# A change to a kernel

A Trainium2 kernel in Tile for eight cores. Each change is traced through the code before it is run; then its result is given, and at the end why.

## The inputs

From the reference program:

~~~python
kernel_name = 'mk_xattn_ffn_d1_seqx_r4_6b7252'
~~~

The reference program's inputs, by name, type and shape, before any split over the cores:

~~~text
x: bfloat16 [2, 512, 1024]
ctx_4096: bfloat16 [2, 1024, 1024]
L0_xattn_x1_scale: bfloat16 [1]
L0_xattn_x1_zp: bfloat16 [1]
L0_xattn_x2_scale: bfloat16 [1]
L0_xattn_x2_zp: bfloat16 [1]
L0_ffn_gate_w: bfloat16 [8, 1024]
L0_ffn_base_w: bfloat16 [1024, 1024]
L0_ffn_base_b: bfloat16 [1024]
L0_ffn_lora_A: bfloat16 [8, 16, 1024]
L0_ffn_lora_B: bfloat16 [8, 1024, 16]
~~~

## The kernel

This version passes the check below.

~~~python
from concourse import bass, mybir
from concourse.libnrt import PhysicalAddress, get_dma_mask_from_physical, logical_to_physical_core_id
from concourse.masks import make_identity
F32 = mybir.dt.float32
BF16 = mybir.dt.bfloat16
F16 = mybir.dt.float16
ALU = mybir.AluOpType
AF = mybir.ActivationFunctionType
ET = mybir.EngineType
P = 128
D = 1024
E = 8
R = 16
EPS = 1e-5
OFF = 1024.0
HALF = 512
Q = 256
AG = R + 1
QR = 32
NS = (QR + AG, QR, QR, QR)
def input_shard_spec():
    return {
        "x": ("core_a", ("core_b", "hbm"), None),
        "ctx_4096": ("core_a", None, None),
    }
def _phys(logical, arm):
    return logical_to_physical_core_id(logical % 128, arm.node_id_4, trn_type="TRN2")
def kernel(tc, ins, outs):
    nc = tc.nc
    out = outs[0][:, :, :].flatten_outer_dims()
    x = ins["x"][:, :, :].flatten_outer_dims()
    ctx = ins["ctx_4096"][:, :, :].flatten_outer_dims()
    W = ins["L0_ffn_base_w"][:, :]
    Bv = ins["L0_ffn_base_b"]
    A = ins["L0_ffn_lora_A"][:, :, :]
    LB, G = ins["L0_ffn_lora_B"][:, :, :], ins["L0_ffn_gate_w"][:, :]
    sc = [ins[f"L0_xattn_{n}"] for n in ("x1_scale", "x1_zp", "x2_scale", "x2_zp")]
    v, s, g, pe, sy = nc.vector, nc.scalar, nc.gpsimd, nc.tensor, nc.sync
    with (
        tc.sbuf_pool(name="const", bufs=1) as cp,
        tc.sbuf_pool(name="work", bufs=1) as wp,
        tc.psum_pool(name="pst", bufs=3) as pst,
        tc.psum_pool(name="psm", bufs=1) as psm,
    ):
        def col(nm, n=1, dt=F32):
            return cp.tile([P, n], dt, name=nm)
        ev = [wp.tile([P, 8, 8, n], BF16, name=f"ev{i}") for i, n in enumerate(NS)]
        res = [wp.tile([P, 8, Q], BF16, name=f"res{q}") for q in range(4)]
        mine = [wp.tile([P, Q], BF16, name=f"mine{q}") for q in range(4)]
        scal = col("scal", 4, BF16)
        idh = cp.tile([P, P], F16, name="idh")
        def load_scal(eng, i):
            eng.dma_start(scal[:, i : i + 1], sc[i][:].rearrange("(a b) -> a b", b=1).broadcast_to([P, 1]))
        with tc.manual_schedule():
            for i in (2, 3):
                load_scal(g, i)
            make_identity(nc, idh[:])
        with (
            tc.manual_schedule(),
            tc.collective(
                replica_groups=[list(range(8))],
                shared_outs=[t[:] for t in ev + res],
                sems=14,
            ) as cc,
        ):
            xt = wp.tile([P, D], BF16, name="xt")
            cv = ctx.rearrange("(h p j) n -> p h j n", h=2, j=4)
            ct = [wp.tile([P, 2, D], BF16, name=f"ct{c}") for c in range(4)]
            ws = wp.tile([P, D], BF16, name="ws")
            ag = wp.tile([AG, D], BF16, name="ag")
            bvt = wp.tile([2, D], BF16, name="bvt")
            lbt = wp.tile([64, E, 256], BF16, name="lbt")
            for h in range(2):
                sy.dma_start(xt[:, h * HALF : (h + 1) * HALF], x[:, h * HALF : (h + 1) * HALF])
            for i in (0, 1):
                load_scal(s, i)
            for j in range(2):
                s.dma_start(ct[0][:, j], cv[:, 0, j, :])
            pid = nc.sync.partition_id()
            Wv = W.rearrange("(q r i) d -> q r i d", q=4, i=QR)
            sy.dma_start(ws[:], Wv[:, bass.ds(pid, 1)].rearrange("q r i d -> q (r i) d"))
            sy.dma_start(ag[0:R, :], A[bass.ds(pid, 1)].rearrange("e r d -> (e r) d"))
            sy.dma_start(ag[R:, :], G[bass.ds(pid, 1), :])
            for j in range(2, 8):
                sy.dma_start(ct[j // 2][:, j % 2], cv[:, j // 4, j % 4, :])
            sy.dma_start(lbt[:], LB.rearrange("e (p j) r -> p e (j r)", j=16))
            sy.dma_start(bvt[:], Bv[:].rearrange("(a b) -> a b", a=1).broadcast_to([2, D]))
            zt = cp.tile([P, HALF], BF16, name="zt")
            v.memset(zt[:], 0.0)
            nhalf = col("nhalf")
            v.memset(nhalf[:], -0.5)
            onesc = col("onesc", 1, F16)
            v.memset(onesc[:], 1.0)
            onesr = cp.tile([2, P], BF16, name="onesr")
            v.memset(onesr[:], 1.0)
            warm = col("warm")
            s.activation(warm[:], nhalf[:], AF.Sigmoid)
            idb = cp.tile([P, P], BF16, name="idb")
            dummy = psm.tile([P, HALF], F32, name="o1")
            def keep_warm(n):
                for _ in range(n):
                    pe.matmul(dummy[:], zt[:, 0:P], zt[:], start=True, stop=True)
            keep_warm(11)
            st1 = cp.tile([P, 2, 6], F32, name="st1")
            for h in range(2):
                v.bn_stats(st1[:, h, :], xt[:, h * HALF : (h + 1) * HALF])
            mv1 = col("mv1", 2)
            v.bn_aggr(mv1[:], st1[:])
            rstd1 = col("rstd1")
            ve1 = col("ve1")
            v.tensor_scalar(ve1[:], mv1[:, 1:2], EPS, None, op0=ALU.add)
            g.tensor_tensor(rstd1[:], ve1[:], nhalf[:], op=ALU.pow)
            v.tensor_copy(idb[:], idh[:])
            sf = col("sf", 4)
            rs = col("rs", 4)
            zo = col("zo", 4)
            def prep(i):
                v.tensor_copy(sf[:, i : i + 2], scal[:, i : i + 2])
                v.reciprocal(rs[:, i : i + 1], sf[:, i : i + 1])
                v.tensor_scalar(zo[:, i + 1 : i + 2], sf[:, i + 1 : i + 2], OFF, None, op0=ALU.add)
            prep(0)
            nz1 = col("nz1")
            v.tensor_scalar(nz1[:], zo[:, 1:2], -1.0, None, op0=ALU.mult)
            rs1, z1o, rs2, z2o = rs[:, 0:1], zo[:, 1:2], rs[:, 2:3], zo[:, 3:4]
            q2 = [wp.tile([P, 2, D], F16, name=f"q2_{c}") for c in range(4)]
            def p1(eng, b, lo=0, hi=D):
                o_, i_ = q2[b // 2][:, b % 2, lo:hi], ct[b // 2][:, b % 2, lo:hi]
                if eng is s:
                    s.activation(o_, i_, AF.Identity, scale=rs2, bias=z2o)
                else:
                    eng.tensor_scalar(o_, i_, rs2, z2o, op0=ALU.mult, op1=ALU.add)
            y = [psm.tile([P, HALF], F32, name=f"y{h}") for h in range(2)]
            q1 = wp.tile([P, D], F16, name="q1")
            q1T = wp.tile([P, 2, 4, P], F16, name="q1T")
            def p2(b, lo=0, hi=D):
                o_ = q2[b // 2][:, b % 2, lo:hi]
                v.tensor_scalar(o_, o_, OFF, OFF + 255.0, op0=ALU.max, op1=ALU.min)
            def mm1(b, hs=(0, 1)):
                for h in hs:
                    pe.matmul(
                        y[h][:],
                        q1T[:, b // 4, b % 4, :],
                        q2[b // 2][:, b % 2, h * HALF : (h + 1) * HALF],
                        start=False,
                        stop=b == 7,
                    )
            a1 = col("a1")
            v.tensor_mul(a1[:], rstd1[:], rs1)
            nb1 = col("nb1")
            v.tensor_scalar(nb1[:], mv1[:, 0:1], a1[:], z1o, op0=ALU.mult, op1=ALU.subtract)
            prep(2)
            rcs = col("rcs")
            g.tensor_mul(rcs[:], rs1, rs2)
            L = cp.tile([P, P], BF16, name="L")
            g.tensor_scalar(L[:], idb[:], rcs[:], 0.0, op0=ALU.mult, op1=ALU.add)
            p1(s, 0)
            p1(g, 1)
            sh = [wp.tile([P, 8, n], BF16, name=f"sh{i}") for i, n in enumerate(NS)]
            tpw = pst.tile([P, 8, P], BF16, name="tp")
            for k in range(8):
                pe.transpose(tpw[:, k, :], ws[:, k * P : (k + 1) * P], idb[:])
            tpg = psm.tile([P, 8, AG + 1], BF16, name="o0")
            for k in range(8):
                pe.transpose(tpg[:, k, 0:AG], ag[:, k * P : (k + 1) * P], idb[0:AG, 0:AG])
            tpq = [pst.tile([P, 4, P], F16, name="tp") for _ in range(2)]
            for h in range(2):
                sl = slice(h * HALF, (h + 1) * HALF)
                v.tensor_scalar(q1[:, sl], xt[:, sl], a1[:], nb1[:], op0=ALU.mult, op1=ALU.subtract)
            for h in range(2):
                sl = slice(h * HALF, (h + 1) * HALF)
                v.tensor_scalar(q1[:, sl], q1[:, sl], OFF, OFF + 255.0, op0=ALU.max, op1=ALU.min)
                for j in range(4):
                    pe.transpose(tpq[h][:, j, :], q1[:, bass.ds(h * HALF + j, P, step=4)], idh[:])
            for h in range(2):
                sl = slice(h * HALF, (h + 1) * HALF)
                pe.matmul(y[h][:], L[:], xt[:, sl], start=True, stop=False)
            v.tensor_scalar(q1T[:, 0], tpq[0][:], z1o, None, op0=ALU.subtract)
            p2(0)
            mm1(0)
            p1(s, 2)
            p2(1)
            mm1(1)
            s.activation(q1T[:, 1], tpq[1][:], AF.Identity, bias=nz1[:])
            p1(g, 3)
            p2(2)
            mm1(2)
            p2(3)
            mm1(3)
            rsum = psm.tile([P, 1], F32, name="sm")
            for k in range(8):
                pe.matmul(rsum[:], q1T[:, k // 4, k % 4, :], onesc[:], start=k == 0, stop=k == 7)
            s.copy(sh[0][:, :, QR:], tpg[:, :, 0:AG])
            for i in range(4):
                s.copy(sh[i][:, :, 0:QR], tpw[:, :, i * QR : (i + 1) * QR])
            p1(g, 4)
            for i in range(4):
                inc = cc.remote_dma_broadcast_einops(
                    ev[i][:].rearrange("p r k q -> p r (k q)"),
                    sh[i][:].rearrange("p k q -> p (k q)"),
                    remote_sem=cc.sems[i],
                    repeat="R p f -> S p R f",
                )
                cc.wait_inc(cc.sems[i], inc, acquire=[ev[i][:]])
            p1(v, 5)
            p2(5)
            mm1(5)
            p1(s, 6, 0, HALF)
            p1(g, 6, HALF, D)
            hib = col("hib", 1, BF16)
            g.tensor_copy(hib[:], rcs[:])
            hif = col("hif")
            g.tensor_copy(hif[:], hib[:])
            lof = col("lof")
            g.tensor_sub(lof[:], rcs[:], hif[:])
            p2(4)
            mm1(4)
            p1(s, 7, HALF, D)
            p2(6)
            p1(v, 7, 0, HALF)
            mm1(6)
            for h in range(2):
                p2(7, h * HALF, (h + 1) * HALF)
                mm1(7, (h,))
            lb2 = wp.tile([64, 16, E, R], BF16, name="lb2")
            for eng, lo in ((g, 0), (s, E // 2)):
                dst = lb2[:, :, lo : lo + E // 2].rearrange("p j e r -> p e j r")
                src = lbt[:, lo : lo + E // 2].rearrange("p e (j r) -> p e j r", r=R)
                if eng is g:
                    g.tensor_copy(dst, src)
                else:
                    s.copy(dst, src)
            R2 = cp.tile([2, P], BF16, name="R2")
            g.tensor_scalar(R2[:], onesr[:], lof[0:2], 0.0, op0=ALU.mult, op1=ALU.add)
            g.tensor_scalar(R2[0:1], onesr[0:1], hif[0:1], 0.0, op0=ALU.mult, op1=ALU.add)
            junk = wp.tile([P, D], BF16, name="junk")
            ss = col("ss", 2)
            v.tensor_scalar(junk[:, 0:HALF], y[0][:], 1.0, None, op0=ALU.mult, op1=ALU.add, accum_out=ss[:, 0:1])
            s.activation(junk[:, HALF:], y[1][:], AF.Identity, accum_out=ss[:, 1:2])
            cs = col("cs")
            v.tensor_mul(cs[:], sf[:, 0:1], sf[:, 2:3])
            ncz = col("ncz")
            v.tensor_scalar(ncz[:], z2o, cs[:], -1.0, op0=ALU.mult, op1=ALU.mult)
            nmean = col("nmean")
            v.tensor_scalar(nmean[:], ss[:, 0:1], ss[:, 1:2], -1.0 / D, op0=ALU.add, op1=ALU.mult)
            ecs = col("ecs")
            g.tensor_mul(ecs[:], rcs[:], rcs[:])
            g.tensor_scalar(ecs[:], ecs[:], EPS * D, 0.0, op0=ALU.mult, op1=ALU.add)
            ex = col("ex")
            g.tensor_mul(ex[:], hif[:], cs[:])
            g.tensor_scalar(ex[:], ex[:], -1.0, 1.0, op0=ALU.mult, op1=ALU.add)
            xd = wp.tile([P, D], BF16, name="xd")
            g.tensor_scalar(xd[:], xt[:], ex[:], 0.0, op0=ALU.mult, op1=ALU.add)
            xn = wp.tile([P, D], BF16, name="xn")
            v.tensor_scalar(xn[:, 0:HALF], y[0][:], nmean[:], None, op0=ALU.add)
            s.activation(xn[:, HALF:], y[1][:], AF.Identity, bias=nmean[:])
            corr = col("corr")
            v.tensor_mul(corr[:], rsum[:], ncz[:])
            xnT = wp.tile([P, 8, P], BF16, name="xnT")
            keep_warm(3)
            BT = wp.tile([P, D], BF16, name="BT")
            tpb = pst.tile([P, 16, 64], BF16, name="tp")
            for j in range(16):
                pe.transpose(tpb[:, j, :], lb2[:, j].rearrange("p e r -> p (e r)"), idb[0:64, 0:64])
            def put_BT(h):
                BTv = BT[:, h * HALF : (h + 1) * HALF].rearrange("q (p j) -> q j p", j=16)
                (s.copy if h else v.tensor_copy)(BTv, tpb[:, :, h * 32 : (h + 1) * 32])
            for h in range(2):
                tpx = pst.tile([P, 4, P], BF16, name="tp")
                for k in range(4):
                    pe.transpose(tpx[:, k, :], xn[:, (h * 4 + k) * P : (h * 4 + k + 1) * P], idb[:])
                v.tensor_copy(xnT[:, h * 4 : h * 4 + 4], tpx[:])
            put_BT(0)
            vv = col("vv")
            s.activation(junk[:], xn[:], AF.Square, accum_out=vv[:])
            rr = col("rr")
            vs = col("vs")
            g.tensor_add(vs[:], vv[:], ecs[:])
            g.tensor_tensor(rr[:], vs[:], nhalf[:], op=ALU.pow)
            rstd = col("rstd")
            g.tensor_scalar(rstd[:], rr[:], 32.0, 0.0, op0=ALU.mult, op1=ALU.add)
            for h in range(2):
                sl = slice(h * HALF, (h + 1) * HALF)
                pe.matmul(y[h][:], R2[:], bvt[:, sl], start=False, stop=True, skip_group_check=True)
            x2b = wp.tile([P, D], F32, name="x2b")
            s.activation(x2b[:, 0:HALF], y[0][:], AF.Identity, scale=cs[:], bias=corr[:])
            g.tensor_add(x2b[:, 0:HALF], x2b[:, 0:HALF], xd[:, 0:HALF])
            lg = psm.tile([P, E, R + 1], F32, name="sm")
            for k in range(8):
                pe.matmul(lg[:], xnT[:, k, :], ev[0][:, :, k, QR:], start=k == 0, stop=k == 7)
            o = [psm.tile([P, Q], F32, name=nm) for nm in ("o0", "o1", "y0", "y1")]
            def mm2(q, ks=range(8)):
                for k in ks:
                    pe.matmul(o[q][:], xnT[:, k, :], ev[q][:, :, k, 0:QR], start=k == 0, stop=False)
            mm2(0)
            mm2(1, range(5))
            top = col("top", 8)
            v.max(top[:], lg[:, :, R])
            dl = col("dl", E)
            v.tensor_scalar(dl[:], lg[:, :, R], top[:, 1:2], None, op0=ALU.subtract)
            z = col("z", E)
            v.scalar_tensor_tensor(z[:], lg[:, :, R], top[:, 0:1], dl[:], op0=ALU.subtract, op1=ALU.add)
            sg = col("sg", E)
            s.activation(sg[:], z[:], AF.Sigmoid, scale=rstd[:])
            s.activation(x2b[:, HALF:], y[1][:], AF.Identity, scale=cs[:], bias=corr[:])
            g.tensor_add(x2b[:, HALF:], x2b[:, HALF:], xd[:, HALF:])
            put_BT(1)
            wm = col("wm", E)
            v.tensor_scalar(wm[:], dl[:], 0.0, 2.0, op0=ALU.is_ge, op1=ALU.mult)
            lowm = cp.tile([P, E, R], F32, name="lowm")
            v.tensor_mul(lowm[:], lg[:, :, 0:R], wm[:].unsqueeze(2).broadcast_to([P, E, R]))
            wl = cp.tile([P, E, R], BF16, name="wl")
            v.tensor_mul(wl[:], lowm[:], sg[:].unsqueeze(2).broadcast_to([P, E, R]))
            tpl = pst.tile([P, P], BF16, name="tp")
            pe.transpose(tpl[:], wl[:].rearrange("p e r -> p (e r)"), idb[:])
            mm2(1, range(5, 8))
            mm2(2, range(1))
            wlT = cp.tile([P, P], BF16, name="wlT")
            v.tensor_copy(wlT[:], tpl[:])
            def finish(q):
                cl = slice(q * Q, (q + 1) * Q)
                pe.matmul(o[q][:], wlT[:], BT[:, cl], start=False, stop=True)
                v.scalar_tensor_tensor(mine[q][:], o[q][:], rstd[:], x2b[:, cl], op0=ALU.mult, op1=ALU.add)
            finish(0)
            finish(1)
            mm2(2, range(1, 8))
            finish(2)
            mm2(3)
            finish(3)
            def sem(q, r):
                if r >= 4:
                    return cc.sems[4 + q]
                if q < 2 and r == 1:
                    return cc.sems[12 + q]
                return cc.sems[8 + q]
            outv = out.rearrange("(r p) f -> p r f", p=P)
            for arm in tc.SwitchCoreId([ET.Pool, ET.SP]):
                me = arm.logical % 8
                base = arm.logical - me
                if me:
                    dst = _phys(base, arm)
                    mask = get_dma_mask_from_physical(arm.pa.phys, dst)
                    pa = PhysicalAddress.from_phys(dst)
                    for q in range(4):
                        cc.remote_dma(
                            res[q][:, me, :],
                            mine[q][:],
                            remote_sem=sem(q, me),
                            pid=pa.pnc,
                            routing_id=pa.rid,
                            dma_engine_mask=mask,
                        )
                else:
                    bits = [0] + [
                        get_dma_mask_from_physical(_phys(base + r, arm), arm.pa.phys).bit_count()
                        for r in range(1, 8)
                    ]
                    def store(eng, q, lo, hi):
                        src = res[q][:, lo:hi] if lo else mine[q][:].unsqueeze(1)
                        if lo:
                            cc.wait_inc(sem(q, lo), sum(bits[lo:hi]), acquire=[src])
                        eng.dma_start(outv[:, lo:hi, q * Q : (q + 1) * Q], src)
                    for eng, q, lo, hi in (
                        (sy, 0, 0, 1),
                        (g, 0, 1, 2),
                        (sy, 1, 0, 1),
                        (g, 1, 1, 2),
                        (sy, 0, 2, 4),
                        (sy, 2, 0, 1),
                        (sy, 0, 4, 8),
                        (sy, 3, 0, 1),
                        (sy, 1, 2, 4),
                        (sy, 1, 4, 8),
                        (sy, 2, 1, 4),
                        (sy, 2, 4, 8),
                        (sy, 3, 1, 4),
                        (sy, 3, 4, 8),
                    ):
                        store(eng, q, lo, hi)
~~~

## The check

Each version is built for the chip and then run in the instruction-level simulator with its race detector on. The run must end, and the outputs must be finite and agree with the reference within bounds. A version can fail by a data race, a semaphore race, a deadlock, NaN or inf, wrong values, a read of memory that it has not written, or a refusal by the build. The simulator fills memory that was never written with NaN and refuses most reads of bytes that still belong to an earlier tile. Tile gives a tile its slot at its first write; tiles of one tag take their slots in the order in which the code first writes them, while other ready work may be reordered; a deadlock over slots is found when the kernel is built. The race detector takes semaphore waits and drains, with what follows from them, as order. Queue order serves between TensorE's matmuls and transposes, except in the row-tile case below; on another engine it does not order a compute instruction's write after an earlier compute instruction's read, whatever the distance. It also counts as data races, when nothing orders them, two engines on one PSUM bank and 32-partition quadrant, reads included; two matmuls from different row tiles of one tiling mode into one bank and quadrant; and two Pool instructions in which different Q7 cores both read or both write the same 16 partitions, the cores being counted from each operand's start partition. A wait on an engine's compute instruction covers its earlier compute instructions. Most reads of SBUF or PSUM bytes last written under another tensor's name are refused, padding included.

## Change 1, to the kernel above

~~~diff
--- before.py
+++ after.py
@@ -221,14 +221,6 @@
             for h in range(2):
                 p2(7, h * HALF, (h + 1) * HALF)
                 mm1(7, (h,))
-            lb2 = wp.tile([64, 16, E, R], BF16, name="lb2")
-            for eng, lo in ((g, 0), (s, E // 2)):
-                dst = lb2[:, :, lo : lo + E // 2].rearrange("p j e r -> p e j r")
-                src = lbt[:, lo : lo + E // 2].rearrange("p e (j r) -> p e j r", r=R)
-                if eng is g:
-                    g.tensor_copy(dst, src)
-                else:
-                    s.copy(dst, src)
             R2 = cp.tile([2, P], BF16, name="R2")
             g.tensor_scalar(R2[:], onesr[:], lof[0:2], 0.0, op0=ALU.mult, op1=ALU.add)
             g.tensor_scalar(R2[0:1], onesr[0:1], hif[0:1], 0.0, op0=ALU.mult, op1=ALU.add)
@@ -260,7 +252,7 @@
             BT = wp.tile([P, D], BF16, name="BT")
             tpb = pst.tile([P, 16, 64], BF16, name="tp")
             for j in range(16):
-                pe.transpose(tpb[:, j, :], lb2[:, j].rearrange("p e r -> p (e r)"), idb[0:64, 0:64])
+                pe.transpose(tpb[:, j, :], lbt[:, :, j * R : (j + 1) * R], idb[0:64, 0:64])
             def put_BT(h):
                 BTv = BT[:, h * HALF : (h + 1) * HALF].rearrange("q (p j) -> q j p", j=16)
                 (s.copy if h else v.tensor_copy)(BTv, tpb[:, :, h * 32 : (h + 1) * 32])
~~~

### Trace

1. The diff has two hunks.
   - Hunk 1 removes tile `lb2` ([64, 16, E, R] BF16, pool `wp`, own tag) and its two fills: `g.tensor_copy` for experts 0-3 and `s.copy` for experts 4-7, both reading `lbt`.
   - Hunk 2 changes the stationary/moving input of 16 PE transposes from `lb2[:, j].rearrange("p e r -> p (e r)")` to `lbt[:, :, j * R : (j + 1) * R]`. The output `tpb[:, j, :]` (tag `tp`, pool `pst`) and identity `idb[0:64, 0:64]` stay.

2. Values. `lbt` is [64, E, 256], filled by `sy.dma_start(lbt[:], LB.rearrange("e (p j) r -> p e (j r)", j=16))`. So `lbt[p, e, j*16 + r] = LB[e, 16p + j, r]`. The removed copy used `src = lbt[...].rearrange("p e (j r) -> p e j r", r=R)` and wrote `lb2[p, j, e, r]`, the same number.
   - j=0: slice 0:16 gives [64, 8, 16]; element (p, e, r) is LB[e, 16p, r]. Same as `lb2[:, 0]`.
   - j=7: slice 112:128, LB[e, 16p+7, r].
   - j=15: slice 240:256, ending exactly at 256.
   
   Both forms iterate e outer, r inner, giving column e*16 + r. The values entering the array are equal.

3. Shape. Is a three-dimensional input legal for the transpose? The old operand was [64, 128]; the new one is [64, 8, 16], free steps 256 and 1, 128 elements. The output is [128, 64]. A merge of e and r would not be possible with steps 256 and 1, and the new line does not ask for one.
   - In the transpose, the data sits as one operand and the identity as the other: `out = in.T @ identity` per the Trainium skill's TensorE page, so the data may be the stationary operand, 64 rows by 128 columns.
   - The kernel's own matmuls give multi-dimensional operands: `ev[0][:, :, k, QR:]` as a [P, 8, 17] moving operand with output `lg[:]` of three dimensions. That is moving, not stationary.
   - Multi-dimensional stationary operand: `q1T[:, b // 4, b % 4, :]` is [P, P] after integer indices, so no printed line shows one. The Trainium skill's SBUF page describes an operand as one start address with step/num pairs up to 4-D; partition dim 0 steps one row, later dims are element steps. [64][256, 8][1, 16] fits.

4. Does the fast weight load forbid it? The Trainium skill's TensorE page says FWL is on when the number of weights is 128 and dtype is not FP32, splitting into four chunks of 32 columns "packed or strided", with a column-step limit. Thirty-two columns are two experts of 16, so each chunk is [256, 2][1, 16], chunk starts 512 elements apart, well inside int16. A strided single step is already used: `q1[:, bass.ds(h * HALF + j, P, step=4)]`. Two-step patterns are not excluded there. What remains is whether the builder's `transpose` checks shape by dimension count; its source is not printed. A check of output partitions against the product of the free sizes gives 128 = 128; one against `shape[1]` alone would see 8. That stays an open risk, not a finding.

5. Start address. Slice j starts at 32j bytes inside the partition; multiples of 2, so aligned. Partitions 0-63 for both data and identity; row tile unchanged.

6. Who writes `lbt`? Only the DMA on `sy`, over all 64 × 8 × 256 elements, under the name `lbt`, before any read in code order. The old waits were DMA to Pool and DMA to ACT, then both to PE. Now PE waits directly on the DMA; Tile tracks that read-after-write and emits the wait, under `tc.manual_schedule()` too, since other reads of DMA'd tiles by PE, such as `ws[:, k * P : ...]` and `ag[:, ...]`, have no manual wait either. `lbt` has its own tag and `bufs=1`, allocated once, so no slot is reused.

7. Waits removed with the block. Pool then goes from `g.tensor_sub(lof...)` to `g.tensor_scalar(R2[:], ...)`, reading `lof[0:2]`. Does the removed `g.tensor_copy` hide a hazard between Pool instructions? R2's writes and `lof` read use partitions 0-1, same Q7 core 0. The semaphores come from Tile by access, so the dependency survives. ACT goes from `p1(s, 7, HALF, D)` to `s.activation(junk[:, HALF:], y[1][:], ...)`, which needs `mm1(7, (1,))`, tracked itself.

8. PSUM. `tpb` is 16×64×2 = 2048 bytes, one bank; tag `tp` with three slots: tpw, tpq0, tpq1, tpb, then two tpx, tpl; order unchanged. PE blocking on lbt cannot cycle: the DMA depends on no compute. SBUF shrinks by 4096 bytes per partition.

9. Weighing: values, races, slots and initialisation close. The riskiest access is the three-dimensional `lbt[:, :, j * R : (j + 1) * R]` as transpose input, closed for content by the `LB.rearrange` line and for form by the operand pattern of the SBUF page, with the builder's shape check unseen. The forecast is a pass, with a build refusal as the one alternative.

Verdict before the run: it passes the check (chance of passing: 77 in 100).

### Result

The version was refused by the build.

~~~text
AssertionError: matmul: the stationary operand (lhsT) lowers to [[2048, 64], [256, 8], [1, 16]], which must be a [K, M] pattern with exactly one free dimension (got 3 dims including the partition dim); slice or rearrange lhsT so its free dims merge (the compiler back end: "RHS AP can only have one free dimension")
~~~

## Trying a fix

The builder demands a stationary operand with one free dimension. `lbt[:, :, j * R : (j + 1) * R]` lowers to [[2048, 64], [256, 8], [1, 16]]: 64 partitions of 8 * 256 = 2048 elements, then eight experts 256 apart, then 16 adjacent elements. The two free dimensions would merge only if the outer step were 16. Hunk 2's transpose line set this off; the removed `lb2` copies had supplied that step. Swapping the operands would make the identity stationary and not transpose. The order of e outer and r inner must stay, because `wlT` has it. So the repair can store each j's 8 * 16 = 128 elements adjacently without the copies. The load of `lbt` can do that: one DMA per expert into a [64, 16, E, R] tile keeps each access at three dimensions.

~~~diff
--- before.py
+++ after.py
@@ -70,5 +70,5 @@
             ag = wp.tile([AG, D], BF16, name="ag")
             bvt = wp.tile([2, D], BF16, name="bvt")
-            lbt = wp.tile([64, E, 256], BF16, name="lbt")
+            lbt = wp.tile([64, 16, E, R], BF16, name="lbt")
             for h in range(2):
                 sy.dma_start(xt[:, h * HALF : (h + 1) * HALF], x[:, h * HALF : (h + 1) * HALF])
@@ -84,5 +84,6 @@
             for j in range(2, 8):
                 sy.dma_start(ct[j // 2][:, j % 2], cv[:, j // 4, j % 4, :])
-            sy.dma_start(lbt[:], LB.rearrange("e (p j) r -> p e (j r)", j=16))
+            for e in range(E):
+                sy.dma_start(lbt[:, :, e, :], LB[e, :, :].rearrange("(p j) r -> p j r", j=16))
             sy.dma_start(bvt[:], Bv[:].rearrange("(a b) -> a b", a=1).broadcast_to([2, D]))
             zt = cp.tile([P, HALF], BF16, name="zt")
@@ -253,5 +254,5 @@
             tpb = pst.tile([P, 16, 64], BF16, name="tp")
             for j in range(16):
-                pe.transpose(tpb[:, j, :], lbt[:, :, j * R : (j + 1) * R], idb[0:64, 0:64])
+                pe.transpose(tpb[:, j, :], lbt[:, j].rearrange("p e r -> p (e r)"), idb[0:64, 0:64])
             def put_BT(h):
                 BTv = BT[:, h * HALF : (h + 1) * HALF].rearrange("q (p j) -> q j p", j=16)
~~~

Each transpose now reads 128 adjacent elements, with steps 16 and 1 that merge, and element (p, j, e, r) is still LB[e, 16p + j, r]. The tile keeps 2048 elements per partition, so space is unchanged. The eight DMAs write disjoint runs of 16 elements and together fill the tile. The new risks are the builder's treatment of these short runs and a transpose that waits on eight loads; both look small. Chance of passing: 86 in 100.

The patched version passed the check.

The run confirms that the build accepts the merged operand and that the outputs agree, for the check; the patched version was not run on a chip. The patch cures the fault and keeps both copies and `lb2` out of the kernel. It gives up the single load of `lbt`: eight DMAs now write runs of 16 elements, 32 bytes, where one wrote 512-byte runs. No other printed stationary operand needs the same mend.

## Why change 1 failed

The rule that decides the case comes from the builder's message: after merging, a stationary operand may keep one free dimension besides its partitions, and the data input of `pe.transpose` is that operand. Before the change, the `lb2` copies protected these lines: `lb2[:, j].rearrange("p e r -> p (e r)")` named adjacent elements.

On a chip. The build refuses this version, so no program exists and nothing reaches a chip.

The trace in hindsight. Step 3 reached the fact and passed over it: "A merge of e and r would not be possible with steps 256 and 1". It then fell back on the general operand layout, assuming without support that the stationary operand may use all of it. Its example `ev[0][:, :, k, QR:]` is a moving operand, as the step itself says.

Step 4 argued from absence: "Two-step patterns are not excluded there". The page it cites speaks of one column step, and `bass.ds(h * HALF + j, P, step=4)` also has only one. It did name a check "by dimension count" as the open risk, but then weighed only comparisons of output partitions with the free sizes, while the real check counts the free dimensions that remain after merging.

The code gave the clue: every other stationary operand reduces to one free step, and the deleted copies did nothing but make e and r adjacent. Step 9 called the form closed while leaving the builder open. Steps 2 and 5 hold, and the patched version feeds the array the values of step 2.

To carry over. When a repacking copy before a PE transpose or matmul is removed, lower the new stationary operand to step/count pairs and check that its free dimensions merge into one; a multi-dimensional moving operand is no precedent.
